# A change to a kernel

A Trainium2 kernel in raw Bass. Each change is traced through the code before it is run; then its result is given, and at the end why.

## The kernel

This version passes the check below. Parts that the changes do not touch are left out, as marked.

~~~python
from contextlib import ExitStack
import numpy as np
import concourse.bass as bass
from concourse import mybir
F32 = mybir.dt.float32
F32R = mybir.dt.float32r
I32 = mybir.dt.int32
U32 = mybir.dt.uint32
ALU = mybir.AluOpType
ACT = mybir.ActivationFunctionType
AX_X = mybir.AxisListType.X
P = 128
EPS = 1e-5
FLT_MAX = float(np.finfo(np.float32).max)
NAN_TO_NUM_INF = 1e4
def gnn_moe_program(nc, x, src, dst, ew, conv, gate_w, gate_b, w1, b1, w2, b2, out):
    N, D = x.shape
    (E,) = src.shape
    NE, _, F = w1.shape
    H = D // P
    TILES = -(-N // P)
    TAIL = N - (TILES - 1) * P
    NPAD = TILES * P
    CHUNKS = -(-E // P)
    GROUPS = -(-CHUNKS // P)
    CROSS = TILES - 1
    BLOCK = 8
    GROUP = 4
    BODY = 2 * BLOCK
    ITER = CHUNKS // BODY
    BLOCKS = CHUNKS // BLOCK
    NGROUP = CHUNKS // GROUP
    XGROUP = CROSS // GROUP
    assert CROSS <= 24 and 96 + CHUNKS <= 512
    assert CHUNKS % BODY == 0 and CROSS % GROUP == 0 and H == 2
    NB = -(-N // 512)
    EARLY = [-(-(CHUNKS * 512 * (j + 1) // N + 8 + GROUP) // BODY) for j in range(NB)]
    EARLY = [i for i in EARLY if i <= ITER - 3]
    FT = F // P
    CAP = max(1, -(-5 * N // (4 * NE)))
    USED = CAP + CAP % 2
    ESLOT = 512
    ST = ESLOT // P
    ROW = 2 * D + 2
    FAR = 1 << 20
    assert CAP <= ESLOT and ST == 4 and NE % 2 == 0 and NE >= 6
    XG = [(0, 4), (4, 10), (10, 16), (16, 22), (22, TILES)]
    h_dram = [nc.dram_tensor(f"h{l}", (N, D), F32, kind="Internal").ap() for l in range(2)]
    ebuf = nc.dram_tensor("expert_rows", (NE * ESLOT, ROW), F32, kind="Internal").ap()
    with ExitStack() as ctx:
        def sb(name, shape, dt=F32):
            return ctx.enter_context(nc.sbuf_tensor(name, shape, dt))
        def sem(name):
            return ctx.enter_context(nc.semaphore(name))
        rows = sb("rows", [P, TILES, ROW])
        msgs = sb("msgs", [P, BODY, D])
        S = sb("S", [P, 2 * GROUP, P])
# ... lines 58 to 62 left out
        offs_f = sb("offs_f", [1, CHUNKS])
        offs = sb("offs", [1, CHUNKS], I32)
        late_f = sb("late_f", [1, NB + 1])
# ... lines 66 to 72 left out
        upper = sb("upper", [P, P])
        ones = sb("ones", [P, P])
# ... lines 75 to 79 left out
        gb = sb("gb", [P, NE])
# ... lines 81 to 86 left out
        sq = sb("sq", [P, TILES])
        rs = sb("rs", [P, TILES])
        warm = sb("warm", [P, 1])
        nmr = sb("nmr", [P, TILES])
        bst = sb("bst", [P, H, NB, 6])
# ... lines 92 to 95 left out
        bsc = sb("bsc", [P, H])
# ... lines 97 to 99 left out
        rank = sb("rank", [P, NE])
        base_i = sb("base_i", [P, NE], I32)
        base = sb("base", [P, NE])
        r1 = sb("r1", [P, TILES])
        r2 = sb("r2", [P, TILES])
        r3 = sb("r3", [P, TILES])
        r4 = sb("r4", [P, TILES])
        tok_i = sb("tok_i", [P, TILES], I32)
        tok_f = sb("tok_f", [P, TILES])
        slot_i = sb("slot_i", [P, TILES], I32)
        with ExitStack() as gnn:
            xnT = gnn.enter_context(nc.sbuf_tensor("xnT", [P, H, NPAD], F32))
            aggT = gnn.enter_context(nc.sbuf_tensor("aggT", [P, H, NPAD + P], F32))
            zT = gnn.enter_context(nc.sbuf_tensor("zT", [P, H, NPAD], F32))
# ... lines 114 to 118 left out
        GE = GROUPS * P
# ... lines 120 to 127 left out
        lg, ex, hot, tot, cum = (
            xnT[:, 1, NPAD - (k + 1) * TILES * NE:NPAD - k * TILES * NE].rearrange("p (t e) -> p t e", e=NE) for k in range(5))
        flat = rows[:, :, :].rearrange("p t r -> p (t r)")
        REST = ROW - D
# ... lines 132 to 138 left out
        bank = [ctx.enter_context(nc.psum_tensor(f"bank{i}", [P, 512], F32)) for i in range(8)]
# ... lines 140 to 144 left out
        consts = sem("consts")
# ... lines 146 to 149 left out
        dve_chain = sem("dve_chain")
# ... lines 151 to 163 left out
        tr_out = sem("tr_out")
# ... lines 165 to 184 left out
        act_in = sem("act_in")
        res_mul = sem("res_mul")
        pe_back = sem("pe_back")
        x1_ready = sem("x1_ready")
        pe_gate = sem("pe_gate")
        lg_ready = sem("lg_ready")
        exp_done = sem("exp_done")
        hot_ready = sem("hot_ready")
        pe_rank = sem("pe_rank")
        slots_ready = sem("slots_ready")
# ... lines 195 to 221 left out
        def expert_bias(i, k, f):
            return cols[:, bass.ds(i * (2 * FT) + (k * FT + f), 1)]
        B2, G, B, BNG, BNB = range(5)
        VEC = NE * FT
        def vec(l, which, h=None):
            c = VEC + (l * 5 + which) * H
            return cols[:, c:c + H] if h is None else cols[:, c + h:c + h + 1]
        PAIRS = [(2 * j, min(2, TILES - 2 * j)) for j in range(-(-TILES // 2))]
        NP = len(PAIRS)
        EDGES_AT = 3
        WIDTH = [min(512, N - 512 * j) for j in range(NB)]
        ZEROED = 2 * GROUP
        ACC = ZEROED + CHUNKS
        T_BANKS = ((6, 7), (5, 6, 7))
        H_BANKS = (4, 5, 0, 1)
        BACK_BANKS = (0, 1, 3, 4)
        STORES = len(XG) + 1
# ... lines 239 to 242 left out
        def experts(eng, one):
            one(0, 0, True, False)
            one(0, 1, False, False)
            with eng.Fori(1, NE // 2 - 1, 1) as i:
                for k in range(2):
                    one(i, k, False, False)
            one(NE // 2 - 1, 0, False, False)
            one(NE // 2 - 1, 1, False, True)
# ... lines 251 to 253 left out
            def load_x(g):
                a, b = XG[g]
                if b == TILES:
                    sp.wait_ge(tail_zero, 1)
                    sp.dma_start(rows[0:TAIL, TILES - 1, D:2 * D], x[(TILES - 1) * P:, :]).then_inc(x_in[g], 16)
                    b -= 1
                sp.dma_start(rows[:, a:b, D:2 * D], xt[:, a:b, :]).then_inc(x_in[g], 16)
# ... lines 261 to 317 left out
        def _(pool):
            nc.gpsimd.memset(metaI[:, 0, GROUPS - 1, :], 0).then_inc(meta_zero, 1)
            nc.gpsimd.memset(metaI[:, 1, GROUPS - 1, :], NPAD + P).then_inc(meta_zero, 1)
            nc.gpsimd.memset(metaF[:, 2, GROUPS - 1, :], 0.0).then_inc(meta_zero, 1)
            nc.gpsimd.memset(colsrc, 0.0).then_inc(meta_zero, 1)
            nc.gpsimd.iota(iota_i[:, :], [[1, P]], base=0, channel_multiplier=0).then_inc(consts, 1)
            nc.gpsimd.iota(bound_i[:, :], [[P, CROSS]], base=P, channel_multiplier=0).then_inc(consts, 1)
            nc.gpsimd.iota(rank_i[:, :], [[-1, NE]], base=NE, channel_multiplier=0).then_inc(consts, 1)
            nc.gpsimd.iota(base_i[:, :], [[ESLOT, NE]], base=0, channel_multiplier=0).then_inc(consts, 1)
            nc.gpsimd.iota(tok_i[:, :], [[P, TILES]], base=0, channel_multiplier=1).then_inc(consts, 1)
            nc.gpsimd.memset(ident[:, :], 0.0).then_inc(consts, 1)
            nc.gpsimd.memset(upper[:, :], 1.0).then_inc(consts, 1)
            nc.gpsimd.memset(ones[:, :], 1.0).then_inc(consts, 1)
            pool.wait_ge(consts, 8)
            nc.gpsimd.affine_select(out=ident[:, :], in_=ident[:, :], compare_op=ALU.not_equal, fill=1.0, base=0,
                                    pattern=[[-1, P]], channel_multiplier=1).then_inc(consts, 1)
# ... lines 334 to 384 left out
            pool.wait_ge(slots_ready, 1)
            for t in range(TILES):
                nc.gpsimd.indirect_dma_start(
# ... lines 388 to 410 left out
        def _(pe):
            pe.wait_ge(consts, 10)
            def rows_to_T(n, j):
                t, w = PAIRS[j]
                pe.wait_ge(rows_norm, n * TILES + t + w)
                B = T_BANKS[n]
                if j >= len(B):
                    pe.wait_ge(tr_out, n * NP + j + 1 - len(B))
                for h in range(H):
                    for k in range(w):
                        mm = nc.tensor.transpose(bank[B[j % len(B)]][:, h * 256 + k * P:h * 256 + (k + 1) * P],
                                                 rows[:, t + k, h * P:(h + 1) * P], ident[:, :])
                mm.then_inc(pe_tr, 1)
            def h_rows(l, j):
# ... lines 425 to 427 left out
                else:
                    pe.wait_ge(act_in, min(NB, -(-(t + w) * P // 512)) * H)
                if l == 0 and j == 2:
                    pe.wait_ge(metaE_done, 3)
                if j >= len(H_BANKS):
                    pe.wait_ge(h_sum, l * NP + j + 1 - len(H_BANKS))
                for k in range(w):
                    o = bank[H_BANKS[j % 4]][:, k * D:(k + 1) * D]
# ... lines 436 to 438 left out
            def z_blocks(first, end):
                for n in range(first * H, end * H):
                    j, fo = divmod(n, H)
                    if n >= 4:
                        pe.wait_ge(z_out, l * NB * H + n - 3)
                    for h in range(H):
                        mm = nc.tensor.matmul(bank[4 + n % 4][:, 0:WIDTH[j]], wc[:, l, 1, h, fo * P:(fo + 1) * P],
                                              aggT[:, h, 512 * j:512 * j + WIDTH[j]], start=(h == 0), stop=(h == H - 1))
                    mm.then_inc(pe_z, 1)
            def edges_to_partitions():
                pe.wait_ge(meta_rel, 1)
                for k in range(3):
                    for g in range(GROUPS):
                        a = relT[:, g, :] if k == 1 else metaF[:, k, g, :]
                        mm = nc.tensor.transpose(bank[k][:, g * P:(g + 1) * P], a, ident[:, :])
                mm.then_inc(p_ready, 1)
                for k in range(3):
                    for g in range(GROUPS):
                        a = farW[:, g, :] if k == 2 else metaF[:, k, g, :]
                        nc.tensor.matmul(bank[3][:, k * 32:k * 32 + CROSS], a, pick[:, g, :], start=(g == 0), stop=(g == GROUPS - 1))
                for g in range(GROUPS):
                    nc.tensor.matmul(bank[3][0:1, 24:25], nfar[:, g:g + 1], ones[:, 0:1], start=(g == 0), stop=(g == GROUPS - 1))
                for g in range(GROUPS):
                    mm = nc.tensor.matmul(bank[3][0:1, 96 + g * P:min(96 + (g + 1) * P, 512)], metaF[:, 1, g, 0:1],
                                          ident[:, 0:min(P, CHUNKS - g * P)], start=True, stop=True)
                mm.then_inc(pe_meta, 1)
# ... lines 465 to 479 left out
            for l in range(2):
# ... lines 481 to 516 left out
                z_blocks(len(EARLY), NB)
                pe.wait_ge(z_out, (l + 1) * NB * H)
            for j, (t, w) in enumerate(PAIRS):
                need = min(NB, -(-(t + w) * P // 512))
                pe.wait_ge(act_in, (NB + need) * H)
                if j >= 4:
                    pe.wait_ge(x1_ready, j - 3)
                for k in range(w):
                    for h in range(H):
                        mm = nc.tensor.transpose(bank[BACK_BANKS[j % 4]][:, k * D + h * P:k * D + (h + 1) * P],
                                                 zT[:, h, (t + k) * P:(t + k + 1) * P], ident[:, :])
                mm.then_inc(pe_back, 1)
            for j in range(NP + 2):
                if j < NP:
# ... lines 531 to 533 left out
                j -= 2
                t, w = PAIRS[j]
                pe.wait_ge(tr_out, NP + j + 1)
                for k in range(w):
                    o = bank[2][:, (t + k) * NE:(t + k + 1) * NE]
                    for h in range(H):
                        mm = nc.tensor.matmul(o, aggT[:, h, (t + k) * P:(t + k + 1) * P], gw[:, h, :], start=(h == 0), stop=(h == H - 1))
            mm.then_inc(pe_gate, 1)
            pe.wait_ge(hot_ready, 1)
            hots = hot[:, :, :].rearrange("p t e -> p (t e)")
            nc.tensor.matmul(bank[3][:, 0:TILES * NE], upper[:, :], hots, start=True, stop=True)
            nc.tensor.matmul(bank[4][:, 0:TILES * NE], ones[:, :], hots, start=True, stop=True).then_inc(pe_rank, 1)
            def expert_in(k, loads):
                pe.wait_ge(erow_in[k], loads)
                for h in range(H):
                    for s in range(ST):
                        mm = nc.tensor.transpose(bank[h][:, s * P:(s + 1) * P], erow[k][:, s, h * P:(h + 1) * P], ident[:, :])
                mm.then_inc(pe_in, 1)
# ... lines 552 to 584 left out
        def _(act):
            def layernorm_sqrt(n, g):
                a, b = XG[g]
                act.wait_ge(var_ready, n * len(XG) + g + 1)
                nc.scalar.activation(sq[:, a:b], sd[:, a:b], ACT.Sqrt).then_inc(sqrt_done, 1)
            def T_out(n, to, j):
                t, w = PAIRS[j]
                act.wait_ge(pe_tr, n * NP + j + 1)
                nc.scalar.copy(to[:, :, t * P:(t + w) * P],
                               bank[T_BANKS[n][j % len(T_BANKS[n])]][:, :].rearrange("p (h n) -> p h n", h=H)[:, :, 0:w * P]).then_inc(tr_out, 1)
            def h_rows_out(l, j):
                t, w = PAIRS[j]
                act.wait_ge(h_sum, l * NP + j + 1)
                nc.scalar.activation(rows[:, t:t + w, 0:D], rows[:, t:t + w, 0:D], ACT.Relu).then_inc(h_out, 1)
            def z_out_blocks(first, end):
                for n in range(first * H, end * H):
                    j, fo = divmod(n, H)
                    act.wait_ge(pe_z, l * NB * H + n + 1)
                    nc.scalar.activation(zT[:, fo, 512 * j:512 * j + WIDTH[j]], bank[4 + n % 4][:, 0:WIDTH[j]], ACT.Identity,
                                         bias=vec(l, B2, fo)).then_inc(z_out, 1)
            def norm_pairs(n, each):
                layernorm_sqrt(n, 0)
                for g, (a, b) in enumerate(XG):
                    act.wait_ge(norm_coef, n * len(XG) + g + 1)
                    for j in range(a // 2, -(-b // 2)):
                        if j == -(-b // 2) - 1:
                            if g + 1 < len(XG):
                                layernorm_sqrt(n, g + 1)
                            elif n:
                                nc.scalar.activation(warm[:, :], sq[:, 0:1], ACT.Exp)
                        for t in range(2 * j, min(2 * j + 2, b)):
                            nc.scalar.activation(rows[:, t, 0:D], rows[:, t, D:2 * D], ACT.Identity, bias=nmr[:, t:t + 1],
                                                 scale=rs[:, t:t + 1]).then_inc(rows_norm, 1)
                        each(j)
            def stage(b, c0):
                nc.scalar.copy(idx_now[:, b, :], metaE[:, 0, bass.ds(c0, BLOCK)])
                nc.scalar.copy(relw_now[:, b, :, :], metaE[:, 1:3, bass.ds(c0, BLOCK)]).then_inc(staged, 1)
# ... lines 622 to 646 left out
            for l in range(2):
# ... lines 648 to 654 left out
                for n, (a, b) in enumerate(zip([0] + ends, ends + [ITER - 1])):
                    with act.Fori(a, b, 1) as i:
                        for k in range(2):
                            act.wait_ge(acc_done, i * BODY + (l * ACC + ZEROED + (k + 1) * BLOCK))
                            stage(k, i * BODY + (k + 2) * BLOCK)
                    if n < len(EARLY):
                        with act.If(late == 0):
                            z_out_blocks(n, n + 1)
# ... lines 663 to 667 left out
                for k in range(2):
# ... lines 669 to 671 left out
                    for n in range(NB * H):
                        j, fo = divmod(n, H)
                        a = zT[:, fo, 512 * j:512 * j + WIDTH[j]]
                        if k == 0:
                            nc.scalar.activation(a, a, ACT.Relu, bias=bof[:, fo:fo + 1], scale=bsc[:, fo:fo + 1]).then_inc(y_out, 1)
                        elif l == 0:
                            nc.scalar.activation(a, a, ACT.Relu, bias=bof[:, fo:fo + 1], scale=bsc[:, fo:fo + 1]).then_inc(act_in, 1)
                        else:
                            act.wait_ge(res_mul, n + 1)
                            nc.scalar.activation(a, a, ACT.Relu, bias=bof[:, fo:fo + 1]).then_inc(act_in, 1)
            act.wait_ge(h_stored, 16 * STORES * 2)
            norm_pairs(1, lambda j: T_out(1, aggT, j - 2) if j >= 2 else None)
            for j in range(NP - 2, NP):
                T_out(1, aggT, j)
            act.wait_ge(lg_ready, 1)
            nc.scalar.activation(ex[:, :, :], lg[:, :, :], ACT.Exp).then_inc(exp_done, 1)
            act.wait_ge(slots_ready, 1)
# ... lines 689 to 692 left out
            def in_high(count):
                act.wait_ge(pe_in, count)
                for h in range(H):
                    nc.scalar.copy(inh[:, h, :], bank[h][:, 0:USED]).then_inc(inh_done, 1)
# ... lines 697 to 716 left out
        def _(dve):
            chain = [0]
            def then(ins):
                chain[0] += 1
                ins.then_inc(dve_chain, 1)
                dve.wait_ge(dve_chain, chain[0])
            def layernorm(n, g, arrived):
                a, b = XG[g]
                for t in range(a, b):
                    arrived(t)
                    c = nc.vector.bn_stats(st[:, t, :], rows[:, t, D:2 * D])
                then(c)
                for t in range(a, b):
                    c = nc.vector.bn_aggr(mv[:, t, :], st[:, t, :])
                then(c)
                nc.vector.tensor_scalar(sd[:, a:b], mv[:, a:b, 1], EPS, None, ALU.add).then_inc(var_ready, 1)
            def layernorm_coef(n, g):
                a, b = XG[g]
                dve.wait_ge(sqrt_done, n * len(XG) + g + 1)
                then(nc.vector.reciprocal(rs[:, a:b], sq[:, a:b]))
                nc.vector.scalar_tensor_tensor(out=nmr[:, a:b], in0=mv[:, a:b, 0], scalar=-1.0, in1=rs[:, a:b],
                                               op0=ALU.mult, op1=ALU.mult).then_inc(norm_coef, 1)
            def h_plus_bias(l, j):
                t, w = PAIRS[j]
                dve.wait_ge(pe_h, l * NP + j + 1)
                nc.vector.tensor_tensor(rows[:, t:t + w, 0:D], bank[H_BANKS[j % 4]][:, 0:w * D].rearrange("p (t d) -> p t d", t=w),
                                        b1row[:, l:l + 1, :].broadcast_to([P, w, D]), ALU.add).then_inc(h_sum, 1)
            nc.vector.memset(rows[:, TILES - 1, D:2 * D], 0.0).then_inc(tail_zero, 1)
            def edges_prepared():
# ... lines 746 to 751 left out
                then(nc.vector.tensor_copy(bound[:, :], bound_i[:, :]))
                dve.wait_ge(meta_f, 1)
# ... lines 754 to 765 left out
            def edges_placed():
                dve.wait_ge(pe_meta, 1)
                nc.vector.tensor_copy(idx_x[:, :], bank[3][:, 0:CROSS])
                nc.vector.tensor_tensor(metaX[:, 1, :], bank[3][:, 32:32 + CROSS], bound[:, :], ALU.subtract)
                nc.vector.tensor_copy(metaX[:, 2, :], bank[3][:, 64:64 + CROSS])
                nc.vector.tensor_copy(late_f[:, NB:], bank[3][0:1, 24:25])
                nc.vector.tensor_copy(offs[:, :], bank[3][0:1, 96:96 + CHUNKS])
                nc.vector.tensor_copy(offs_f[:, :], bank[3][0:1, 96:96 + CHUNKS]).then_inc(metaE_done, 1)
            def x_arrived(t):
                g = next(g for g, (a, b) in enumerate(XG) if a <= t < b)
                if XG[g][0] == t:
                    dve.wait_ge(x_in[g], 32 if XG[g][1] == TILES else 16)
# ... lines 778 to 794 left out
            for j, i in enumerate(EARLY):
                c = nc.vector.tensor_scalar(late_f[:, j:j + 1], offs_f[:, i * BODY - GROUP:i * BODY - GROUP + 1], 512.0 * (j + 1), None, ALU.is_lt)
            then(c)
            then(nc.vector.tensor_reduce(late_f[:, 0:1], late_f[:, :], AX_X, ALU.add))
            nc.vector.tensor_copy(late_i[:, :], late_f[:, 0:1]).then_inc(late_ready, 1)
            dve.wait_ge(late_ready, 1)
            late = dve.value_load(late_i[0:1, 0:1], min_val=0, max_val=E + NB)
            def build_S(half, q):
                b, c0 = (q // 2) % 2, (q % 2) * GROUP
                for k in range(GROUP):
                    c = nc.vector.tensor_scalar(S[:, half * GROUP + k, :], iota_f[:, :], relw_now[:, b, 0, c0 + k:c0 + k + 1],
                                                relw_now[:, b, 1, c0 + k:c0 + k + 1], ALU.is_equal, ALU.mult)
                c.then_inc(s_ready, 1)
            def stats(n):
                j, fo = divmod(n, H)
                return nc.vector.bn_stats(bst[:, fo, j, :], zT[:, fo, 512 * j:512 * j + WIDTH[j]])
            def z_stats(n):
                dve.wait_ge(z_out, l * NB * H + n + 1)
                return stats(n)
            for l in range(2):
# ... lines 815 to 822 left out
                for n, (a, b) in enumerate(zip([0] + ends, ends + [ITER])):
                    with dve.Fori(a, b, 1) as i:
                        for q in range(4):
# ... lines 826 to 833 left out
                            for k in range(GROUP):
                                dve.wait_ge(acc_done, i * BODY + (l * ACC + ZEROED + q * GROUP + k))
                                a = aggT[:, :, bass.ds(at[k], P)]
                                o = bank[2 * (q % 2) + k // 2][:, (k % 2) * 256:(k % 2 + 1) * 256].rearrange("p (h n) -> p h n", h=H)
                                nc.vector.tensor_tensor(a, a, o, ALU.add).then_inc(acc_done, 1)
                    if n < len(EARLY):
                        with dve.If(late == 0):
                            for k in range(n * H, (n + 1) * H):
                                z_stats(k)
# ... lines 843 to 860 left out
                for k in range(2):
# ... lines 862 to 875 left out
                    then(nc.vector.tensor_tensor(bms[:, :], bmv[:, :, 0], bsc[:, :], ALU.mult))
                    nc.vector.tensor_tensor(bof[:, :], vec(l, (B, BNB)[k]), bms[:, :], ALU.subtract).then_inc(coef_ready, 1)
            dve.wait_ge(coef_ready, 4)
            for n in range(NB * H):
                j, fo = divmod(n, H)
                a = zT[:, fo, 512 * j:512 * j + WIDTH[j]]
                nc.vector.scalar_tensor_tensor(out=a, in0=a, scalar=bsc[:, fo:fo + 1], in1=xnT[:, fo, 512 * j:512 * j + WIDTH[j]],
                                               op0=ALU.mult, op1=ALU.add).then_inc(res_mul, 1)
            done = 0
            for g, (a, b) in enumerate(XG):
# ... lines 886 to 890 left out
                done = -(-b // 2)
                layernorm(1, g, lambda t: dve.wait_ge(x1_ready, t // 2 + 1))
                if g:
                    layernorm_coef(1, g - 1)
            layernorm_coef(1, len(XG) - 1)
            dve.wait_ge(pe_gate, 1)
            L = bank[2][:, 0:TILES * NE].rearrange("p (t e) -> p t e", e=NE)
            def wide(a):
                return a[:, :].rearrange("p (t o) -> p t o", o=1).broadcast_to([P, TILES, NE])
            def each(a):
                return a[:, :].rearrange("p (o e) -> p o e", o=1).broadcast_to([P, TILES, NE])
            then(nc.vector.tensor_tensor(lg[:, :, :], L, each(gb), ALU.add))
            then(nc.vector.tensor_reduce(r1[:, :], lg[:, :, :], AX_X, ALU.max))
            nc.vector.tensor_tensor(lg[:, :, :], lg[:, :, :], wide(r1), ALU.subtract).then_inc(lg_ready, 1)
            dve.wait_ge(exp_done, 1)
            nc.vector.tensor_reduce(r1[:, :], ex[:, :, :], AX_X, ALU.max)
            then(nc.vector.tensor_reduce(r2[:, :], ex[:, :, :], AX_X, ALU.add))
            then(nc.vector.reciprocal(r3[:, :], r2[:, :]))
            nc.vector.tensor_tensor(rows[:, :, 2 * D + 1], r1[:, :], r3[:, :], ALU.mult)
            then(nc.vector.tensor_tensor(hot[:, :, :], ex[:, :, :], wide(r1), ALU.is_equal))
            then(nc.vector.tensor_tensor(hot[:, :, :], hot[:, :, :], each(rank), ALU.mult))
            then(nc.vector.tensor_reduce(r2[:, :], hot[:, :, :], AX_X, ALU.max))
            then(nc.vector.tensor_tensor(hot[:, :, :], hot[:, :, :], wide(r2), ALU.is_equal))
            then(nc.vector.tensor_scalar(r3[:, :], tok_f[:, :], float(N), None, ALU.is_lt))
            nc.vector.tensor_tensor(hot[:, :, :], hot[:, :, :], wide(r3), ALU.mult).then_inc(hot_ready, 1)
            dve.wait_ge(pe_rank, 1)
            then(nc.vector.tensor_copy(tot[:, :, :].rearrange("p t e -> p (t e)"), bank[4][:, 0:TILES * NE]))
            nc.vector.memset(cum[:, 0, :], 0.0)
            then(nc.vector.tensor_copy(cum[:, 1:, :], tot[:, :TILES - 1, :]))
            a, b, step = cum, tot, 1
            while step < TILES:
                nc.vector.tensor_copy(b[:, 0:step, :], a[:, 0:step, :])
                then(nc.vector.tensor_tensor(b[:, step:, :], a[:, step:, :], a[:, :TILES - step, :], ALU.add))
                a, b, step = b, a, 2 * step
            before = a
            then(nc.vector.tensor_tensor(cum[:, :, :], before[:, :, :], bank[3][:, 0:TILES * NE].rearrange("p (t e) -> p t e", e=NE), ALU.add))
            nc.vector.tensor_tensor(tot[:, :, :], hot[:, :, :], each(base), ALU.mult)
            then(nc.vector.tensor_tensor(cum[:, :, :], cum[:, :, :], hot[:, :, :], ALU.mult))
            nc.vector.tensor_reduce(r1[:, :], cum[:, :, :], AX_X, ALU.add)
            then(nc.vector.tensor_reduce(r2[:, :], tot[:, :, :], AX_X, ALU.add))
            nc.vector.tensor_scalar(r4[:, :], r1[:, :], float(CAP), float(FAR), ALU.is_gt, ALU.mult)
            then(nc.vector.scalar_tensor_tensor(out=r2[:, :], in0=r1[:, :], scalar=-1.0, in1=r2[:, :], op0=ALU.add, op1=ALU.add))
            nc.vector.tensor_scalar(r3[:, :], r3[:, :], -float(FAR), float(FAR), ALU.mult, ALU.add)
            then(nc.vector.tensor_tensor(r2[:, :], r2[:, :], r4[:, :], ALU.add))
            nc.vector.tensor_tensor(slot_i[:, :], r2[:, :], r3[:, :], ALU.add).then_inc(slots_ready, 1)
            for part in (hidh, hidl):
                for f in range(FT):
                    nc.vector.tensor_scalar(part[:, f, USED:], iota_f[:, 0:ESLOT - USED], 0.0, None, ALU.mult).then_inc(pads_done, 1)
            dve.wait_ge(w1h_done, 1)
            nc.vector.tensor_tensor(w1l[:, :, :], we1[:, :, :], w1h[:, :, :].bitcast(F32), ALU.subtract).then_inc(w1l_done, 1)
            dve.wait_ge(w2h_done, 1)
            nc.vector.tensor_tensor(w2l[:, :, :], we2[:, :, :], w2h[:, :, :].bitcast(F32), ALU.subtract).then_inc(w2l_done, 1)
            def in_low(count):
                for h in range(H):
                    dve.wait_ge(inh_done, count - H + h + 1)
                    nc.vector.tensor_tensor(inl[:, h, :], bank[h][:, 0:USED], inh[:, h, :].bitcast(F32), ALU.subtract).then_inc(inl_done, 1)
# ... lines 947 to 991 left out
_INS = ["x", "src", "dst", "edge_weight"] + [f"L0_gnn_{k}" for k in (
# ... lines 993 to 995 left out
def build(nc, ap, out):
    conv = []
    for l in (1, 2):
        c = {k: ap[f"L0_gnn_c{l}_{k}"] for k in ("w1", "b1", "w2", "b2", "g", "b")}
        c["bng"], c["bnb"] = ap[f"L0_gnn_bn{l}_g"], ap[f"L0_gnn_bn{l}_b"]
        conv.append(c)
    f = {k: ap[f"L0_ffn_{k}"] for k in ("gate_w", "gate_b", "w1", "b1", "w2", "b2")}
    gnn_moe_program(nc, ap["x"], ap["src"], ap["dst"], ap["edge_weight"], conv, f["gate_w"], f["gate_b"],
                    f["w1"], f["b1"], f["w2"], f["b2"], out)
def kernel(**inputs):
# ... lines 1006 to 1010 left out
    for name in _INS:
        a = _np.ascontiguousarray(inputs[name])
        arrays[f"in_{name}"] = a
        aps[name] = nc.dram_tensor(f"in_{name}", a.shape, mybir.dt.from_np(a.dtype), kind="ExternalInput").ap()
    out = nc.dram_tensor("out_x", arrays["in_x"].shape, F32, kind="ExternalOutput").ap()
# ... lines 1016 to 1019 left out
~~~

## The check

Each version is built for the chip and then run in the instruction-level simulator with its race detector on. The run must end, and the outputs must be finite and agree with the reference within bounds. A version can fail by a data race, a semaphore race, a deadlock, NaN or inf, wrong values, a read of memory that it has not written, or a refusal by the build. The simulator fills memory that was never written with NaN and refuses most reads of bytes that still belong to an earlier tile.

## Change 1, to the kernel above

~~~diff
--- before.py
+++ after.py
@@ -33,9 +33,18 @@
     XGROUP = CROSS // GROUP
     assert CROSS <= 24 and 96 + CHUNKS <= 512
     assert CHUNKS % BODY == 0 and CROSS % GROUP == 0 and H == 2
-    NB = -(-N // 512)
-    EARLY = [-(-(CHUNKS * 512 * (j + 1) // N + 8 + GROUP) // BODY) for j in range(NB)]
-    EARLY = [i for i in EARLY if i <= ITER - 3]
+    def chunks_by(node):
+        return -(-CHUNKS * node // N) + 8 + GROUP
+    START, EARLY = [0], []
+    while chunks_by(START[-1] + 512) <= (ITER - 2) * BODY:
+        START.append(START[-1] + 512)
+        EARLY.append(-(-chunks_by(START[-1]) // BODY))
+    more = ((ITER - 2) * BODY - 8 - GROUP - 1) * N // CHUNKS
+    if more > START[-1]:
+        START.append(more)
+        EARLY.append(ITER - 2)
+    START += list(range(START[-1] + 512, N, 512)) + [N]
+    NB = len(START) - 1
     FT = F // P
     CAP = max(1, -(-5 * N // (4 * NE)))
     USED = CAP + CAP % 2
@@ -86,7 +95,6 @@
         sd = sb("sd", [P, TILES])
         sq = sb("sq", [P, TILES])
         rs = sb("rs", [P, TILES])
-        warm = sb("warm", [P, 1])
         nmr = sb("nmr", [P, TILES])
         bst = sb("bst", [P, H, NB, 6])
         bmv = sb("bmv", [P, H, 2])
@@ -100,6 +108,11 @@
         rank = sb("rank", [P, NE])
         base_i = sb("base_i", [P, NE], I32)
         base = sb("base", [P, NE])
+        keep = sb("keep", [P, NE, 14])
+        invalid = sb("invalid", [P, TILES])
+        valid = sb("valid", [P, 1])
+        keep1 = sb("keep1", [P, NE, TILES - 14])
+        carry = sb("carry", [P, NE])
         r1 = sb("r1", [P, TILES])
         r2 = sb("r2", [P, TILES])
         r3 = sb("r3", [P, TILES])
@@ -125,8 +138,15 @@
             for k in range(2))
         farW = edges[:, 7 * GE:8 * GE].rearrange("p (g e) -> p g e", e=P)
         far = edges[:, 8 * GE:9 * GE].rearrange("p (g e) -> p g e", e=P)
-        lg, ex, hot, tot, cum = (
-            xnT[:, 1, NPAD - (k + 1) * TILES * NE:NPAD - k * TILES * NE].rearrange("p (t e) -> p t e", e=NE) for k in range(5))
+        PARTS = [(0, 14), (14, TILES)]
+        at = [0]
+        def tables(a, b):
+            t = []
+            for _ in range(6):
+                at[0] += NE * (b - a)
+                t.append(xnT[:, 1, NPAD - at[0]:NPAD - at[0] + NE * (b - a)].rearrange("p (e t) -> p e t", e=NE))
+            return t
+        gate_tables = [tables(a, b) for a, b in PARTS]
         flat = rows[:, :, :].rearrange("p t r -> p (t r)")
         REST = ROW - D
         erow, erest = ([flat[:, a + i * ST * w:a + (i + 1) * ST * w].rearrange("p (s r) -> p s r", s=ST) for i in range(2)]
@@ -136,6 +156,7 @@
         yo = msgs[:, 0:ST, :]
         hidf = msgs[:, ST:, :].rearrange("p j d -> p (j d)")[:, 0:4 * USED].rearrange("p (i s) -> p i s", i=4)
         fill = we1[:, 0, 0:ROW]
+        keeps = [k[:, :, :].rearrange("p e t -> p (e t)") for k in (keep, keep1)]
         bank = [ctx.enter_context(nc.psum_tensor(f"bank{i}", [P, 512], F32)) for i in range(8)]
         x_in = [sem(f"x_in{g}") for g in range(len(XG))]
         meta_zero = sem("meta_zero")
@@ -229,7 +250,9 @@
         PAIRS = [(2 * j, min(2, TILES - 2 * j)) for j in range(-(-TILES // 2))]
         NP = len(PAIRS)
         EDGES_AT = 3
-        WIDTH = [min(512, N - 512 * j) for j in range(NB)]
+        WIDTH = [b - a for a, b in zip(START, START[1:])]
+        def blocks_to(tile):
+            return sum(a < tile * P for a in START[:-1])
         ZEROED = 2 * GROUP
         ACC = ZEROED + CHUNKS
         T_BANKS = ((6, 7), (5, 6, 7))
@@ -323,7 +346,7 @@
             nc.gpsimd.iota(iota_i[:, :], [[1, P]], base=0, channel_multiplier=0).then_inc(consts, 1)
             nc.gpsimd.iota(bound_i[:, :], [[P, CROSS]], base=P, channel_multiplier=0).then_inc(consts, 1)
             nc.gpsimd.iota(rank_i[:, :], [[-1, NE]], base=NE, channel_multiplier=0).then_inc(consts, 1)
-            nc.gpsimd.iota(base_i[:, :], [[ESLOT, NE]], base=0, channel_multiplier=0).then_inc(consts, 1)
+            nc.gpsimd.iota(base_i[:, :], [[ESLOT, NE]], base=-1, channel_multiplier=0).then_inc(consts, 1)
             nc.gpsimd.iota(tok_i[:, :], [[P, TILES]], base=0, channel_multiplier=1).then_inc(consts, 1)
             nc.gpsimd.memset(ident[:, :], 0.0).then_inc(consts, 1)
             nc.gpsimd.memset(upper[:, :], 1.0).then_inc(consts, 1)
@@ -382,8 +405,10 @@
                         if u % GROUP == GROUP - 1:
                             pool.wait_ge(x_got, 16 * (l * CROSS + u + 1))
             pool.wait_ge(filled, 16 * NE * ST)
-            pool.wait_ge(slots_ready, 1)
             for t in range(TILES):
+                for p, (a, b) in enumerate(PARTS):
+                    if t == a:
+                        pool.wait_ge(slots_ready, p + 1)
                 nc.gpsimd.indirect_dma_start(
                     out=ebuf, out_offset=bass.IndirectOffsetOnAxis(ap=slot_i[:, t:t + 1], axis=0),
                     in_=rows[:, t, :], in_offset=None, bounds_check=NE * ESLOT - 1, oob_is_err=False,
@@ -426,7 +451,7 @@
                 if l == 0:
                     pe.wait_ge(tr_out, j + 1)
                 else:
-                    pe.wait_ge(act_in, min(NB, -(-(t + w) * P // 512)) * H)
+                    pe.wait_ge(act_in, blocks_to(t + w) * H)
                 if l == 0 and j == 2:
                     pe.wait_ge(metaE_done, 3)
                 if j >= len(H_BANKS):
@@ -443,7 +468,7 @@
                         pe.wait_ge(z_out, l * NB * H + n - 3)
                     for h in range(H):
                         mm = nc.tensor.matmul(bank[4 + n % 4][:, 0:WIDTH[j]], wc[:, l, 1, h, fo * P:(fo + 1) * P],
-                                              aggT[:, h, 512 * j:512 * j + WIDTH[j]], start=(h == 0), stop=(h == H - 1))
+                                              aggT[:, h, START[j]:START[j + 1]], start=(h == 0), stop=(h == H - 1))
                     mm.then_inc(pe_z, 1)
             def edges_to_partitions():
                 pe.wait_ge(meta_rel, 1)
@@ -517,8 +542,7 @@
                 z_blocks(len(EARLY), NB)
                 pe.wait_ge(z_out, (l + 1) * NB * H)
             for j, (t, w) in enumerate(PAIRS):
-                need = min(NB, -(-(t + w) * P // 512))
-                pe.wait_ge(act_in, (NB + need) * H)
+                pe.wait_ge(act_in, (NB + blocks_to(t + w)) * H)
                 if j >= 4:
                     pe.wait_ge(x1_ready, j - 3)
                 for k in range(w):
@@ -526,11 +550,19 @@
                         mm = nc.tensor.transpose(bank[BACK_BANKS[j % 4]][:, k * D + h * P:k * D + (h + 1) * P],
                                                  zT[:, h, (t + k) * P:(t + k + 1) * P], ident[:, :])
                 mm.then_inc(pe_back, 1)
+            def rank_part(p):
+                hots = gate_tables[p][2].rearrange("p e t -> p (e t)")
+                n = hots.shape[1]
+                pe.wait_ge(hot_ready, p + 1)
+                nc.tensor.matmul(bank[(0, 3)[p]][:, 0:n], upper[:, :], hots, start=True, stop=True)
+                nc.tensor.matmul(bank[(1, 4)[p]][:, 0:n], ones[:, :], hots, start=True, stop=True).then_inc(pe_rank, 1)
             for j in range(NP + 2):
                 if j < NP:
                     rows_to_T(1, j)
                 if j < 2:
                     continue
+                if j == NP:
+                    rank_part(0)
                 j -= 2
                 t, w = PAIRS[j]
                 pe.wait_ge(tr_out, NP + j + 1)
@@ -538,11 +570,9 @@
                     o = bank[2][:, (t + k) * NE:(t + k + 1) * NE]
                     for h in range(H):
                         mm = nc.tensor.matmul(o, aggT[:, h, (t + k) * P:(t + k + 1) * P], gw[:, h, :], start=(h == 0), stop=(h == H - 1))
-            mm.then_inc(pe_gate, 1)
-            pe.wait_ge(hot_ready, 1)
-            hots = hot[:, :, :].rearrange("p t e -> p (t e)")
-            nc.tensor.matmul(bank[3][:, 0:TILES * NE], upper[:, :], hots, start=True, stop=True)
-            nc.tensor.matmul(bank[4][:, 0:TILES * NE], ones[:, :], hots, start=True, stop=True).then_inc(pe_rank, 1)
+                if (t + w) in (PARTS[0][1], TILES):
+                    mm.then_inc(pe_gate, 1)
+            rank_part(1)
             def expert_in(k, loads):
                 pe.wait_ge(erow_in[k], loads)
                 for h in range(H):
@@ -600,7 +630,7 @@
                 for n in range(first * H, end * H):
                     j, fo = divmod(n, H)
                     act.wait_ge(pe_z, l * NB * H + n + 1)
-                    nc.scalar.activation(zT[:, fo, 512 * j:512 * j + WIDTH[j]], bank[4 + n % 4][:, 0:WIDTH[j]], ACT.Identity,
+                    nc.scalar.activation(zT[:, fo, START[j]:START[j + 1]], bank[4 + n % 4][:, 0:WIDTH[j]], ACT.Identity,
                                          bias=vec(l, B2, fo)).then_inc(z_out, 1)
             def norm_pairs(n, each):
                 layernorm_sqrt(n, 0)
@@ -610,8 +640,6 @@
                         if j == -(-b // 2) - 1:
                             if g + 1 < len(XG):
                                 layernorm_sqrt(n, g + 1)
-                            elif n:
-                                nc.scalar.activation(warm[:, :], sq[:, 0:1], ACT.Exp)
                         for t in range(2 * j, min(2 * j + 2, b)):
                             nc.scalar.activation(rows[:, t, 0:D], rows[:, t, D:2 * D], ACT.Identity, bias=nmr[:, t:t + 1],
                                                  scale=rs[:, t:t + 1]).then_inc(rows_norm, 1)
@@ -652,14 +680,13 @@
                 stage(0, 0)
                 stage(1, BLOCK)
                 ends = [e + 1 for e in EARLY]
-                for n, (a, b) in enumerate(zip([0] + ends, ends + [ITER - 1])):
+                for n, (a, b) in enumerate(zip([0] + ends, ends)):
                     with act.Fori(a, b, 1) as i:
                         for k in range(2):
                             act.wait_ge(acc_done, i * BODY + (l * ACC + ZEROED + (k + 1) * BLOCK))
                             stage(k, i * BODY + (k + 2) * BLOCK)
-                    if n < len(EARLY):
-                        with act.If(late == 0):
-                            z_out_blocks(n, n + 1)
+                    with act.If(late == 0):
+                        z_out_blocks(n, n + 1)
                 act.wait_ge(acc_done, l * ACC + ZEROED + (BLOCKS - 1) * BLOCK)
                 stage(0, CHUNKS)
                 with act.If(late > 0):
@@ -671,7 +698,7 @@
                     act.wait_ge(coef_ready, 2 * l + k + 1)
                     for n in range(NB * H):
                         j, fo = divmod(n, H)
-                        a = zT[:, fo, 512 * j:512 * j + WIDTH[j]]
+                        a = zT[:, fo, START[j]:START[j + 1]]
                         if k == 0:
                             nc.scalar.activation(a, a, ACT.Relu, bias=bof[:, fo:fo + 1], scale=bsc[:, fo:fo + 1]).then_inc(y_out, 1)
                         elif l == 0:
@@ -680,12 +707,19 @@
                             act.wait_ge(res_mul, n + 1)
                             nc.scalar.activation(a, a, ACT.Relu, bias=bof[:, fo:fo + 1]).then_inc(act_in, 1)
             act.wait_ge(h_stored, 16 * STORES * 2)
-            norm_pairs(1, lambda j: T_out(1, aggT, j - 2) if j >= 2 else None)
+            def exp_part(p):
+                act.wait_ge(lg_ready, p + 1)
+                nc.scalar.activation(gate_tables[p][1], gate_tables[p][0], ACT.Exp).then_inc(exp_done, 1)
+            def second_pair(j):
+                if j >= 2:
+                    T_out(1, aggT, j - 2)
+                if j == NP - 2:
+                    exp_part(0)
+            norm_pairs(1, second_pair)
             for j in range(NP - 2, NP):
                 T_out(1, aggT, j)
-            act.wait_ge(lg_ready, 1)
-            nc.scalar.activation(ex[:, :, :], lg[:, :, :], ACT.Exp).then_inc(exp_done, 1)
-            act.wait_ge(slots_ready, 1)
+            exp_part(1)
+            act.wait_ge(slots_ready, 2)
             act.wait_ge(w1_raw, 16)
             nc.scalar.copy(w1h[:, :, :], we1[:, :, :]).then_inc(w1h_done, 1)
             act.wait_ge(w2_raw, 16)
@@ -749,7 +783,13 @@
                 nc.vector.tensor_copy(base[:, :], base_i[:, :])
                 nc.vector.tensor_copy(tok_f[:, :], tok_i[:, :])
                 nc.vector.tensor_copy(rows[:, :, 2 * D].bitcast(I32), tok_i[:, :])
+                for k in (keep, keep1):
+                    nc.vector.memset(k[:, :, :], 1.0)
                 then(nc.vector.tensor_copy(bound[:, :], bound_i[:, :]))
+                for k in (keep, keep1):
+                    nc.vector.memset(k[:, :, 0], 0.0)
+                nc.vector.tensor_scalar(invalid[:, :], tok_f[:, :], float(N), float(FAR), ALU.is_ge, ALU.mult)
+                nc.vector.tensor_scalar(valid[:, :], tok_f[:, TILES - 1:], float(N), None, ALU.is_lt)
                 dve.wait_ge(meta_f, 1)
                 for g in range(GROUPS):
                     nc.vector.tensor_scalar(gt_first[:, g, :], bound[:, :], metaF[:, 1, g, 0:1], None, ALU.is_gt)
@@ -793,7 +833,7 @@
             dve.wait_ge(metaE_done, 4)
             nc.vector.memset(late_f[:, len(EARLY):NB], 0.0)
             for j, i in enumerate(EARLY):
-                c = nc.vector.tensor_scalar(late_f[:, j:j + 1], offs_f[:, i * BODY - GROUP:i * BODY - GROUP + 1], 512.0 * (j + 1), None, ALU.is_lt)
+                c = nc.vector.tensor_scalar(late_f[:, j:j + 1], offs_f[:, i * BODY - GROUP:i * BODY - GROUP + 1], float(START[j + 1]), None, ALU.is_lt)
             then(c)
             then(nc.vector.tensor_reduce(late_f[:, 0:1], late_f[:, :], AX_X, ALU.add))
             nc.vector.tensor_copy(late_i[:, :], late_f[:, 0:1]).then_inc(late_ready, 1)
@@ -807,7 +847,7 @@
                 c.then_inc(s_ready, 1)
             def stats(n):
                 j, fo = divmod(n, H)
-                return nc.vector.bn_stats(bst[:, fo, j, :], zT[:, fo, 512 * j:512 * j + WIDTH[j]])
+                return nc.vector.bn_stats(bst[:, fo, j, :], zT[:, fo, START[j]:START[j + 1]])
             def z_stats(n):
                 dve.wait_ge(z_out, l * NB * H + n + 1)
                 return stats(n)
@@ -820,7 +860,8 @@
                 dve.wait_ge(staged, l * (BLOCKS + 1) + 1)
                 build_S(0, 0)
                 ends = [e + 2 for e in EARLY]
-                for n, (a, b) in enumerate(zip([0] + ends, ends + [ITER])):
+                assert ends[-1] == ITER
+                for n, (a, b) in enumerate(zip([0] + ends, ends)):
                     with dve.Fori(a, b, 1) as i:
                         for q in range(4):
                             dve.wait_ge(p_ready, i * 4 + (l * NGROUP + q + 1))
@@ -836,10 +877,9 @@
                                 a = aggT[:, :, bass.ds(at[k], P)]
                                 o = bank[2 * (q % 2) + k // 2][:, (k % 2) * 256:(k % 2 + 1) * 256].rearrange("p (h n) -> p h n", h=H)
                                 nc.vector.tensor_tensor(a, a, o, ALU.add).then_inc(acc_done, 1)
-                    if n < len(EARLY):
-                        with dve.If(late == 0):
-                            for k in range(n * H, (n + 1) * H):
-                                z_stats(k)
+                    with dve.If(late == 0):
+                        for k in range(n * H, (n + 1) * H):
+                            z_stats(k)
                 with dve.If(late > 0):
                     dve.wait_ge(acc_done, (l + 1) * ACC)
                     for g in range(XGROUP):
@@ -878,8 +918,8 @@
             dve.wait_ge(coef_ready, 4)
             for n in range(NB * H):
                 j, fo = divmod(n, H)
-                a = zT[:, fo, 512 * j:512 * j + WIDTH[j]]
-                nc.vector.scalar_tensor_tensor(out=a, in0=a, scalar=bsc[:, fo:fo + 1], in1=xnT[:, fo, 512 * j:512 * j + WIDTH[j]],
+                a = zT[:, fo, START[j]:START[j + 1]]
+                nc.vector.scalar_tensor_tensor(out=a, in0=a, scalar=bsc[:, fo:fo + 1], in1=xnT[:, fo, START[j]:START[j + 1]],
                                                op0=ALU.mult, op1=ALU.add).then_inc(res_mul, 1)
             done = 0
             for g, (a, b) in enumerate(XG):
@@ -893,46 +933,63 @@
                 if g:
                     layernorm_coef(1, g - 1)
             layernorm_coef(1, len(XG) - 1)
-            dve.wait_ge(pe_gate, 1)
-            L = bank[2][:, 0:TILES * NE].rearrange("p (t e) -> p t e", e=NE)
-            def wide(a):
-                return a[:, :].rearrange("p (t o) -> p t o", o=1).broadcast_to([P, TILES, NE])
-            def each(a):
-                return a[:, :].rearrange("p (o e) -> p o e", o=1).broadcast_to([P, TILES, NE])
-            then(nc.vector.tensor_tensor(lg[:, :, :], L, each(gb), ALU.add))
-            then(nc.vector.tensor_reduce(r1[:, :], lg[:, :, :], AX_X, ALU.max))
-            nc.vector.tensor_tensor(lg[:, :, :], lg[:, :, :], wide(r1), ALU.subtract).then_inc(lg_ready, 1)
-            dve.wait_ge(exp_done, 1)
-            nc.vector.tensor_reduce(r1[:, :], ex[:, :, :], AX_X, ALU.max)
-            then(nc.vector.tensor_reduce(r2[:, :], ex[:, :, :], AX_X, ALU.add))
-            then(nc.vector.reciprocal(r3[:, :], r2[:, :]))
-            nc.vector.tensor_tensor(rows[:, :, 2 * D + 1], r1[:, :], r3[:, :], ALU.mult)
-            then(nc.vector.tensor_tensor(hot[:, :, :], ex[:, :, :], wide(r1), ALU.is_equal))
-            then(nc.vector.tensor_tensor(hot[:, :, :], hot[:, :, :], each(rank), ALU.mult))
-            then(nc.vector.tensor_reduce(r2[:, :], hot[:, :, :], AX_X, ALU.max))
-            then(nc.vector.tensor_tensor(hot[:, :, :], hot[:, :, :], wide(r2), ALU.is_equal))
-            then(nc.vector.tensor_scalar(r3[:, :], tok_f[:, :], float(N), None, ALU.is_lt))
-            nc.vector.tensor_tensor(hot[:, :, :], hot[:, :, :], wide(r3), ALU.mult).then_inc(hot_ready, 1)
-            dve.wait_ge(pe_rank, 1)
-            then(nc.vector.tensor_copy(tot[:, :, :].rearrange("p t e -> p (t e)"), bank[4][:, 0:TILES * NE]))
-            nc.vector.memset(cum[:, 0, :], 0.0)
-            then(nc.vector.tensor_copy(cum[:, 1:, :], tot[:, :TILES - 1, :]))
-            a, b, step = cum, tot, 1
-            while step < TILES:
-                nc.vector.tensor_copy(b[:, 0:step, :], a[:, 0:step, :])
-                then(nc.vector.tensor_tensor(b[:, step:, :], a[:, step:, :], a[:, :TILES - step, :], ALU.add))
-                a, b, step = b, a, 2 * step
-            before = a
-            then(nc.vector.tensor_tensor(cum[:, :, :], before[:, :, :], bank[3][:, 0:TILES * NE].rearrange("p (t e) -> p t e", e=NE), ALU.add))
-            nc.vector.tensor_tensor(tot[:, :, :], hot[:, :, :], each(base), ALU.mult)
-            then(nc.vector.tensor_tensor(cum[:, :, :], cum[:, :, :], hot[:, :, :], ALU.mult))
-            nc.vector.tensor_reduce(r1[:, :], cum[:, :, :], AX_X, ALU.add)
-            then(nc.vector.tensor_reduce(r2[:, :], tot[:, :, :], AX_X, ALU.add))
-            nc.vector.tensor_scalar(r4[:, :], r1[:, :], float(CAP), float(FAR), ALU.is_gt, ALU.mult)
-            then(nc.vector.scalar_tensor_tensor(out=r2[:, :], in0=r1[:, :], scalar=-1.0, in1=r2[:, :], op0=ALU.add, op1=ALU.add))
-            nc.vector.tensor_scalar(r3[:, :], r3[:, :], -float(FAR), float(FAR), ALU.mult, ALU.add)
-            then(nc.vector.tensor_tensor(r2[:, :], r2[:, :], r4[:, :], ALU.add))
-            nc.vector.tensor_tensor(slot_i[:, :], r2[:, :], r3[:, :], ALU.add).then_inc(slots_ready, 1)
+            def wide(v, a, b):
+                return v[:, a:b].rearrange("p (o t) -> p o t", o=1).broadcast_to([P, NE, b - a])
+            def each(v, n):
+                return v[:, :].rearrange("p (e o) -> p e o", o=1).broadcast_to([P, NE, n])
+            def by_token(table):
+                return table.rearrange("p e t -> p t e")
+            def choose(p):
+                a, b = PARTS[p]
+                n = b - a
+                lg, ex, hot, hb, _, _ = gate_tables[p]
+                logits = bank[2][:, a * NE:b * NE].rearrange("p (t e) -> p e t", e=NE)
+                dve.wait_ge(pe_gate, p + 1)
+                then(nc.vector.tensor_tensor(lg, logits, each(gb, n), ALU.add))
+                then(nc.vector.tensor_reduce(r1[:, a:b], by_token(lg), AX_X, ALU.max))
+                nc.vector.tensor_tensor(lg, lg, wide(r1, a, b), ALU.subtract).then_inc(lg_ready, 1)
+                dve.wait_ge(exp_done, p + 1)
+                nc.vector.tensor_reduce(r2[:, a:b], by_token(ex), AX_X, ALU.add)
+                then(nc.vector.tensor_reduce(r1[:, a:b], by_token(ex), AX_X, ALU.max))
+                nc.vector.reciprocal(r3[:, a:b], r2[:, a:b])
+                then(nc.vector.tensor_tensor(hot, ex, wide(r1, a, b), ALU.is_equal))
+                nc.vector.tensor_tensor(rows[:, a:b, 2 * D + 1], r1[:, a:b], r3[:, a:b], ALU.mult)
+                then(nc.vector.tensor_tensor(hot, hot, each(rank, n), ALU.mult))
+                then(nc.vector.tensor_reduce(r4[:, a:b], by_token(hot), AX_X, ALU.max))
+                c = nc.vector.tensor_tensor(hot, hot, wide(r4, a, b), ALU.is_equal)
+                if b == TILES:
+                    then(c)
+                    c = nc.vector.tensor_scalar(hot[:, :, n - 1], hot[:, :, n - 1], valid[:, 0:1], None, ALU.mult)
+                c.then_inc(hot_ready, 1)
+                dve.wait_ge(hot_ready, p + 1)
+                then(nc.vector.tensor_tensor(hb, hot, each(base, n), ALU.mult))
+                then(nc.vector.tensor_reduce(r2[:, a:b], by_token(hb), AX_X, ALU.add))
+                nc.vector.tensor_tensor(r2[:, a:b], r2[:, a:b], invalid[:, a:b], ALU.add)
+            def slots(p):
+                a, b = PARTS[p]
+                n = b - a
+                _, _, hot, _, upto, cum = gate_tables[p]
+                in_tile, whole = (bank[k][:, 0:NE * n].rearrange("p (e t) -> p e t", e=NE) for k in ((0, 1), (3, 4))[p])
+                flat2 = upto.rearrange("p e t -> p (e t)")
+                dve.wait_ge(pe_rank, p + 1)
+                nc.vector.tensor_copy(cum, in_tile)
+                then(nc.vector.tensor_tensor_scan(flat2, keeps[p], bank[(1, 4)[p]][:, 0:NE * n], 0.0, ALU.mult, ALU.add))
+                c = nc.vector.tensor_tensor(cum, cum, upto, ALU.add)
+                if p == 0:
+                    nc.vector.tensor_copy(carry[:, :], upto[:, :, n - 1])
+                else:
+                    then(c)
+                    c = nc.vector.tensor_tensor(cum, cum, each(carry, n), ALU.add)
+                then(c)
+                then(nc.vector.tensor_tensor(cum, cum, whole, ALU.subtract))
+                then(nc.vector.tensor_tensor(cum, cum, hot, ALU.mult))
+                then(nc.vector.tensor_reduce(r1[:, a:b], by_token(cum), AX_X, ALU.add))
+                nc.vector.tensor_scalar(r4[:, a:b], r1[:, a:b], float(CAP), float(FAR), ALU.is_gt, ALU.mult)
+                then(nc.vector.tensor_tensor(r2[:, a:b], r2[:, a:b], r1[:, a:b], ALU.add))
+                nc.vector.tensor_tensor(slot_i[:, a:b], r2[:, a:b], r4[:, a:b], ALU.add).then_inc(slots_ready, 1)
+            for p in range(2):
+                choose(p)
+                slots(p)
             for part in (hidh, hidl):
                 for f in range(FT):
                     nc.vector.tensor_scalar(part[:, f, USED:], iota_f[:, 0:ESLOT - USED], 0.0, None, ALU.mult).then_inc(pads_done, 1)
~~~

### Trace

1. The diff in order.
 - Node blocks: `START`, `EARLY`, `NB` and `WIDTH` are recomputed, and `blocks_to` is added.
 - SBUF: `warm` is removed; `keep`, `keep1`, `invalid`, `valid` and `carry` are added.
 - The gate tables in `xnT[:, 1, ...]` go from five in (t e) order to six per part in (e t) order, for `PARTS` (0,14) and (14,TILES).
 - `base_i` starts at -1.
 - Pool waits on `slots_ready` once per part.
 - PE: z slices use `START`; `rank_part` uses banks 0/1 and 3/4; `pe_gate` is incremented twice.
 - ACT: `exp_part` and `second_pair`; loops end with `zip([0] + ends, ends)`.
 - DVE: the `keep` fills, the late threshold, z slices, loop ends, then `choose` and `slots` per part.

2. Sizes. `XG` has `(22, TILES)`, `CROSS <= 24` and `CROSS % 4 == 0`, so TILES = 25, CROSS = 24, NP = 13 and NPAD = 3200. Pairs 0..11 hold two tiles and pair 12 holds one. `CAP <= 512` needs NE >= 8. N, E and NE are not printed; NE = 8, N = 3100 and CHUNKS = 400 serve as an example.

3. Are the blocks sound? ITER = 25, limit 23*16 = 368.
 - `chunks_by(512)` = 67+12 = 79, giving EARLY 5. `chunks_by(2560)` = 331+12 = 343, giving 22. 3072 gives 409 and stops the loop.
 - `more` = 355*3100//400 = 2751, and EARLY gets 23. START ends 2560, 2751, 3100, so NB = 7 and the last widths are 191 and 349.
 - The exit condition of the while keeps `more` below START[-1]+512, so no width exceeds 512.
 - `late_f` has columns 0..5 from EARLY and column 6 zeroed by the memset.

4. Can the loop ends hang? DVE ends at 23+2 = 25 = ITER, as its assert asks. ACT ends at 24; its trip i = 23 stages blocks 48 and 49, the last two, then `z_out_blocks(5, 6)`. PE's z blocks 10 and 11 wait for z_out 7 and 8, which ACT gives at earlier split points. PE's own loop ends are left out. The printed parts show no cycle.

5. Does `blocks_to` count right? Tile end 2*128 = 256 gives 1 block; tile 22 gives 2816, so six starts (0..2560, 2751) lie below it. `act_in` advances H per block, and the waits use `* H`. This agrees.

6. Constants: who writes `keep`, `invalid` and `valid`? DVE fills `keep` with 1.0, `then(... bound ...)` waits, and afterwards column 0 is zeroed. `tok_f` was written before that wait. All precede `choose` on the same engine by many chained instructions. The added SBUF is about 0.9 KiB.

7. Arithmetic of slots. The scan computes keep*previous + total, restarting at t = 0 of each expert. `cum + upto - whole` is the inclusive rank within the tile plus all earlier tiles; part 1 adds `carry`, which is `upto[:, :, 13]`. Base 512e-1 plus the one-based rank gives the old slot. Invalid tokens get FAR from `invalid`, and `valid` masks their `hot` entries in the last tile. The scan has one PSUM input, and `cum - whole` also has one, which the Trainium skill's PSUM page permits. Values agree with the old code.

8. Pool: does scatter of tile 0 read finished rows? `slots_ready` 1 follows `pe_gate` 1, `tr_out` and ACT's normalisation; `rows[:, 0:14, 2D+1]` is written by DVE earlier in the same chain. Tile 14 waits for 2. Both parts are ordered. ACT's first overlay write, `w1h`, now waits for `slots_ready` 2. Where other overlays lie is left out.

9. Deadlock in the gate pipeline? PE issues gate pair 6 at outer j = 8 and increments `pe_gate` (t+w = 14). ACT reaches `exp_part(0)` after `T_out(1, 9)`, by which time `sqrt_done` for group 4 was given at pair 10, so DVE can reach `choose(0)`. `rank_part(0)` at outer j = 13 waits for `hot_ready` 1, which needs only that exp. ACT then does pair 12 and the last T_outs, PE does pairs 11 and 12, and part 1 follows. No cycle.

10. Banks of `rank_part`: 0 and 1 were last read by DVE for x1, before `choose(0)` on DVE, and `hot_ready` carries that to PE. Banks 3 and 4 are covered likewise.

11. Bank 2 remains. PE writes `o = bank[2][:, (t + k) * NE:(t + k + 1) * NE]` for every tile, on all 128 partitions. DVE reads `bank[2][:, a * NE:b * NE]` in `then(nc.vector.tensor_tensor(lg, logits, ...))` after `dve.wait_ge(pe_gate, p + 1)`. Before the change the single `pe_gate` came after the last gate matmul, so no PE write could accompany the read. What keeps PE out of bank 2 during the part 0 read?
 - After incrementing at outer j = 8, PE goes on with pairs 7, 8, 9 and 10 at outer j = 9..12. Their waits are `rows_norm`, `tr_out` for the T bank, and `tr_out` NP+8..NP+11, all from ACT.
 - The first PE wait on DVE's part 0 work is `hot_ready` 1 inside `rank_part(0)` at j = 13, which protects only pairs 11 and 12.
 - In the other direction DVE waits only for pair 6. Its program order puts `layernorm_coef(1, 4)` first, which needs `sqrt_done` 5, and ACT gives that after `T_out(1, 7)`. That orders ACT's copy of pair 7 before the DVE read, not PE's gate matmuls of pairs 7..10.

12. Can they meet in time? After `T_out(1, 7)` PE may begin pair 7's gate matmuls, while ACT runs one small Sqrt and DVE one reciprocal and one scalar_tensor_tensor, then the bank 2 read. Pair 7 holds four fp32 matmuls with weight loads, so the windows lie close together; pairs 8..10 follow with no order either.

13. Are the bytes disjoint? With NE = 8 the read covers columns 0..111 and the writes start at 112. But the Trainium skill's PSUM page says a TensorE write and a VectorE access in one bank and quadrant collide even at disjoint columns, so protection has to be by bank and quadrant. All partitions take part on both sides. The fault is real under that rule; whether the race detector flags an unordered pair at disjoint columns of one bank is the uncertainty.

14. Forecast: arithmetic, waits and node blocks trace clean on the printed lines. The one fault found is DVE's part 0 logits read of bank 2 against PE's gate writes of pairs 7..10, which no semaphore orders. A race report of the PSUM bank kind is expected first; a pass remains possible if the check judges by bytes.

Verdict before the run: it fails with a data race (chance of passing: 45 in 100).

### Result

The version failed with a data race.

~~~text
PsumBankConflict: PSUM bank conflict (core 0): DVE READ(bank2) and the earlier PE WRITE(bank2) both use PSUM bank 2, partitions 0-31, and nothing orders them: the earlier instruction is PE instruction #2030 and engine DVE is only synchronized with PE instructions through #2017.
Prior Instruction I-2775 :  PE Matmult wait:S[tr_out]>=22 out=[dt.float32@bank2_set+128:[[512, 128], [1, 8]]] in=[dt.float32@gw_set:[[16, 128], [1, 8]], dt.float32@aggT_set+2048:[[6656, 128], [1, 128]]] start_tensor_calc=True stop_tensor_calc=False tile_size=(128, 128) tile_position=(0, 0) 
Current Instruction I-8679 : DVE TensorTensor wait:S[pe_gate]>=1 out=[dt.float32@xnT_set+6288:[[6400, 128], [1, 112]]] in=[dt.float32@bank2_set:[[512, 128], [1, 8], [8, 14]], dt.float32@gb_set:[[8, 128], [1, 8], [0, 14]]] op=AluOpType.add  update:S[dve_chain]++1
~~~

## Trying a fix

Step 11 found it: DVE I-8679, the part 0 read after `pe_gate` 1, meets PE I-2775, a later gate write at bank 2 column 128, tile 16; DVE is synchronized only through PE #2017, not #2030. Part 1 logits need another bank: bank 3 is free then, without an added wait.

~~~diff
--- before.py
+++ after.py
@@ -568,5 +568,5 @@
                 pe.wait_ge(tr_out, NP + j + 1)
                 for k in range(w):
-                    o = bank[2][:, (t + k) * NE:(t + k + 1) * NE]
+                    o = bank[2 if t < PARTS[0][1] else 3][:, (t + k) * NE:(t + k + 1) * NE]
                     for h in range(H):
                         mm = nc.tensor.matmul(o, aggT[:, h, (t + k) * P:(t + k + 1) * P], gw[:, h, :], start=(h == 0), stop=(h == H - 1))
@@ -944,5 +944,5 @@
                 n = b - a
                 lg, ex, hot, hb, _, _ = gate_tables[p]
-                logits = bank[2][:, a * NE:b * NE].rearrange("p (t e) -> p e t", e=NE)
+                logits = bank[2 + p][:, a * NE:b * NE].rearrange("p (t e) -> p e t", e=NE)
                 dve.wait_ge(pe_gate, p + 1)
                 then(nc.vector.tensor_tensor(lg, logits, each(gb, n), ALU.add))
~~~

PE leaves bank 2 after tile 13. Its first bank 3 gate write follows `rows_norm` for tile 19, hence `norm_coef` of group 3, which DVE gives after all of `x1_ready`, so the old bank 3 reads are over. `rank_part(1)` overwrites bank 3 only after `hot_ready` 2, past the logits read. No new wait can deadlock. The remaining risk is a second fault in the left-out overlays or expert code. Chance of passing: 84 in 100.

The patched version passed the check.

The run confirms that splitting the gate logits over banks 2 and 3 removes the reported conflict; the patched version was not run on a chip. It cures the fault and gives up no overlap. "Part 1 logits need another bank" is false: a `lg_ready` wait before pair 7's gate matmuls would order them too. That the old bank 3 reads end before `x1_ready` is complete rests on left-out lines.

## Why change 1 failed

In the passing kernel a single `mm.then_inc(pe_gate, 1)` after the loop came behind every gate write.

The deciding rule is in the Trainium skill's PSUM page: protection is by bank and quadrant. The columns are disjoint, yet the page measured such pairs raising PSUM_COLLISION with wrong reads, so a chip is harmed when they overlap in time (not run).

The trace in hindsight. The forecast leaned the right way, and step 11 decided it by the true cause. Step 5 is false: "six starts (0..2560, 2751) lie below it"; in its own example there are seven below 2816. Step 11's "The first PE wait on DVE's part 0 work is `hot_ready` 1" holds for direct waits only, and pair 10 is protected too: it waits for `tr_out` 24, which ACT gives only after `exp_part(0)` waited for `lg_ready` 1, so the read precedes pair 10. Its "pairs 7..10", repeated in steps 12 and 14 ("pairs 8..10 follow with no order either"), should be pairs 7, 8 and 9. Step 11's "needs `sqrt_done` 5" is also wrong in its number: the wait is `n * len(XG) + g + 1` with n = 1 and g = 4, which is 10; the order drawn from it stands. The first result settles step 13's doubt: the check judges by bank, not by bytes. Steps 4 and 8 touched left-out lines and said so; NE = 8 in step 2 was an example that the message confirms.

To carry over. When one completion semaphore is split so that a reader starts on part of a PSUM bank, check that each later write of the producer goes to another bank or quadrant, waits for the read, or is waited for by the reader, whatever the columns; follow waits through third engines to see which writes are exposed.
